# A change to a kernel

A Trainium2 kernel in raw Bass. Each change is traced through the code before it is run; then its result is given, and at the end why.

## The inputs

From the reference program:

~~~python
kernel_name = 'mk_metaformer_d1_conv_nchw128_r2_7d71d3'
_drawn_inputs = setup_inputs
def setup_inputs(seed: int=0):
    np.random.seed(seed)
    _w = jnp.asarray
    def _rec_inputs():
        import jax
        import jax.numpy as jnp
        _gk = jax.random.key(seed)
        x = 7.22e-05 + 1 * jax.random.normal(jax.random.fold_in(_gk, 1), (16, 64, 32, 32), jnp.float32)
        return x
    x = _rec_inputs()
    def _L0_conv_setup():
        import jax, jax.numpy as jnp
        import numpy as np
        from jax import lax
        def _conv2d_nchw(x, w, pad_h):
            return lax.conv_general_dilated(x, w, window_strides=(1, 1), padding=((pad_h, pad_h), (0, 0)), dimension_numbers=('NCHW', 'OIHW', 'NCHW'))
        key = jax.random.key(seed)
        ks = jax.random.split(key, 7)
        B, C, S, W = (16, 64, 32, 32)
        NH = 64
        return {'image': jax.random.normal(ks[0], (B, C, S, W), dtype=jnp.float32), 'w_itos': jax.random.normal(ks[1], (4 * NH, C, 3, 1), dtype=jnp.float32) * 0.05, 'b_itos': jax.random.normal(ks[2], (4 * NH,), dtype=jnp.float32) * 0.05, 'w_stos': jax.random.normal(ks[3], (4 * NH, NH, 3, 1), dtype=jnp.float32) * 0.05, 'b_stos': jax.random.normal(ks[4], (4 * NH,), dtype=jnp.float32) * 0.05, 'h0': jax.random.normal(ks[5], (NH, W, 1), dtype=jnp.float32), 'c0': jax.random.normal(ks[6], (NH, W, 1), dtype=jnp.float32)}
    _L0_conv_all = _L0_conv_setup()
    _L0_conv_in = {k: v for k, v in _L0_conv_all.items() if k in ('w_itos', 'b_itos', 'w_stos', 'b_stos', 'h0', 'c0')}
    del _L0_conv_all
    def _L0_ffn_setup():
        import jax, jax.numpy as jnp
        import numpy as np
        B, S, D, E, H, O, K = (256, 1024, 64, 32, 256, 64, 8)
        key = jax.random.key(seed)
        k0, k1, k2, k3 = jax.random.split(key, 4)
        x = jax.random.normal(k0, (B, S, D), dtype=jnp.float32)
        gate_w = jax.random.normal(k1, (E, D), dtype=jnp.float32) * (1.0 / np.sqrt(D))
        gate_b = jnp.zeros((E,), dtype=jnp.float32)
        weight1 = jax.random.uniform(k2, (E, D + 1, H), dtype=jnp.float32, minval=-1.0, maxval=1.0) * (1.0 / np.sqrt(D + 1))
        weight2 = jax.random.uniform(k3, (E, H + 1, O), dtype=jnp.float32, minval=-1.0, maxval=1.0) * (1.0 / np.sqrt(H + 1))
        return {'x': x, 'gate_w': gate_w, 'gate_b': gate_b, 'weight1': weight1, 'weight2': weight2}
    _L0_ffn_all = _L0_ffn_setup()
    _L0_ffn_in = {k: v for k, v in _L0_ffn_all.items() if k in ('gate_w', 'gate_b', 'weight1', 'weight2')}
    del _L0_ffn_all
    return {'x': x, 'L0_conv_w_itos': _L0_conv_in['w_itos'], 'L0_conv_b_itos': _L0_conv_in['b_itos'], 'L0_conv_w_stos': _L0_conv_in['w_stos'], 'L0_conv_b_stos': _L0_conv_in['b_stos'], 'L0_conv_h0': _L0_conv_in['h0'], 'L0_conv_c0': _L0_conv_in['c0'], 'L0_ffn_gate_w': _L0_ffn_in['gate_w'], 'L0_ffn_gate_b': _L0_ffn_in['gate_b'], 'L0_ffn_weight1': _L0_ffn_in['weight1'], 'L0_ffn_weight2': _L0_ffn_in['weight2']}
def setup_inputs(seed=0):
    import zlib
    import numpy as np
    out = dict(_drawn_inputs(seed))
    spreads = {'L0_ffn_gate_b': (0.0, 0.1)}
    factors = {'L0_conv_b_stos': 3.137,
     'L0_ffn_gate_w': 8.0,
     'L0_ffn_weight1': 8.0,
     'L0_ffn_weight2': 8.0}
    for name, (base, spread) in spreads.items():
        noise = np.random.default_rng([zlib.crc32(name.encode()), seed]).standard_normal(out[name].shape)
        drawn = base * np.exp(spread * noise) if base else spread * noise
        out[name] = jnp.asarray(drawn.astype(out[name].dtype))
    for name, factor in factors.items():
        out[name] = (out[name] * factor).astype(out[name].dtype)
    return out
~~~

## The kernel

This version passes the check below. Parts that the changes do not touch are left out, as marked.

~~~python
from contextlib import ExitStack
import concourse.bass as bass
from concourse import mybir
F32 = mybir.dt.float32
F16 = mybir.dt.float16
ACT = mybir.ActivationFunctionType
ALU = mybir.AluOpType
AX = mybir.AxisListType
B, C, S, W = 16, 64, 32, 32
E, K, H = 32, 8, 256
NB = B // 2
COLS = NB * W
RT = 4
TOK = RT * W
NT = S // RT
NG = NB // 2
QUAD = 4
GATES = 4 * C
GATE_ORDER = (3, 2, 0, 1)
PAD = W + 2
W_STACKS = ((1, 0, 0), (1, 1, 1), (1, 2, 2), (1, 0, 1), (0, 0, 0), (0, 1, 1), (0, 0, 1))
H_PARTS, H_PAIR, X_PARTS, X_PAIR = (0, 1, 2), 3, (4, 5), 6
H_STACKS, X_STACKS = range(4), range(4, 7)
EPS_CONV, EPS_FFN = 1e-6, 1e-5
EARLY = 6
YS = 4
DMA = 16
BN = 6
X_LOADS = ((0, 1), (1, 2), (2, 4), (4, 8))
AHEAD = 3
class Tile:
    def __init__(self, n, half, par):
        self.n, self.half, self.par = n, half, par
    def shift(self, d):
        p = self.par + d
        return Tile(self.n + d, self.half + p // 2, p % 2)
def known(v):
    return isinstance(v, int)
def wait(eng, sem, value):
    if not known(value) or value > 0:
        eng.wait_ge(sem, value)
def metaformer(nc, x, w_itos, b_itos, w_stos, b_stos, h0, c0, gate_w, gate_b, w1, w2, out, scratch0, scratch1):
    ctx = ExitStack()
    with ctx:
        def sb(name, shape, dt=F32):
            return ctx.enter_context(nc.sbuf_tensor(name, shape, dt))
        def sem(name):
            return ctx.enter_context(nc.semaphore(name))
# ... lines 49 to 64 left out
        b2 = sb("b2", [C, E])
        xc = sb("xc", [128, NB, NT, TOK])
        x_in = sb("x_in", [128, NB, TOK])
        st0 = sb("st0", [128, 2, B, BN])
        v0 = sb("v0", [128, 2, 4, B])
        r0 = sb("r0", [128, 2, B])
        r0t = sb("r0t", [B, 2, TOK])
        rb_xr = sb("rb_xr", [128, 2, NB * TOK])
        rb = rb_xr[:, 0, :].rearrange("p (b t) -> p b t", b=NB)
        xr = rb_xr[:, 1, :].rearrange("p (s b w) -> p s b w", s=RT, b=NB)
# ... lines 75 to 79 left out
        sg_o = sb("sg_o", [128, COLS])
        sg_f = sb("sg_f", [128, COLS])
        sg_i = sb("sg_i", [128, COLS])
        th_g = sb("th_g", [128, COLS])
        h32 = sb("h32", [128, 2, COLS])
        cell = sb("cell", [128, 2, COLS])
        fc = sb("fc", [128, COLS])
        ig = sb("ig", [128, COLS])
        x1t = sb("x1t", [128, 2, NB, TOK])
        xtok = sb("xtok", [128, NT, B, C])
        st1 = sb("st1", [128, B, BN])
        v1 = sb("v1", [128, 4, B])
        r1 = sb("r1", [128, B])
        r1t = sb("r1t", [B, TOK])
        rbf = sb("rbf", [128, NG, TOK])
        lgr = sb("lgr", [128, NG, TOK])
        lg = sb("lg", [128, NG, NT, TOK])
        cands = sb("cands", [128, NG, 2 * K])
        top = sb("top", [128, NG, K])
        top_e = sb("top_e", [128, NG, K])
        gb_max = sb("gb_max", [128, NG])
        gb_sub = sb("gb_sub", [128, NG])
        esum = sb("esum", [128, NG])
        rsum = sb("rsum", [128, NG])
        pooled = sg_o[:, :].rearrange("p (g c) -> p g c", c=C)
        pmean = sb("pmean", [128, NG])
        mask = sb("mask", [128, QUAD])
        rmask = sb("rmask", [128, NG, QUAD])
        tail_room = x_stks[:, :, :, :, :].rearrange("p a b c k -> p (a b c k)").bitcast(F32)
        unpicked = [tail_room[:, NT * TOK * g:NT * TOK * g + NT * TOK] for g in range(NG)]
        y = tail_room.rearrange("p (a k) -> p a k", a=YS)
        hid = xtok[:, 0:2, :, :].rearrange("p a b c -> p (a b c)").rearrange("p (q h) -> p q h", h=H)
        hid_t = rb_xr[:, :, :].rearrange("p a (q k j) -> p (a q) k j", k=2, j=128)
        pool_t = w_stack[0:C + 1, :, :, :].rearrange("p a n k -> p (a n k)")[:, 0:2 * B * E] \
            .rearrange("p (e i) -> p e i", e=E)
        o_img = h32[:, :, :].rearrange("p a k -> p (a k)")
        o_t = lgr[0:C, :, :].rearrange("p g (i e) -> p (g i) e", e=E)
        o_blk = x1t[:, 0, :, :].rearrange("p b k -> p (b k)").rearrange("p (g q c) -> p g q c", g=NG, q=QUAD)
        pick_t = x1t[:, :, :, :]
        psum = [ctx.enter_context(nc.psum_tensor(f"ps{i}", [128, 512], F32)) for i in range(8)]
        ps_of, ps_ig = psum[0:2], psum[2:4]
        ps_t = psum[4:6]
        ps_lg, ps_r = psum[6], psum[7]
        PICK_BANKS = psum[4:6] + psum[0:2]
        POOL_BANKS = psum[2:4] + psum[6:8]
        PT_BANK = psum[4]
        HID_BANKS = psum[0:2] + psum[4:6]
        HT_BANKS = psum[2:4] + psum[6:8]
        OT_BANKS = (psum[1], psum[4])
        OB_BANK = psum[5]
        Y_BANKS = psum[6:8] + psum[2:4] + psum[0:2] + psum[4:6]
        s_const = sem("s_const")
        s_const2 = sem("s_const2")
        s_wld = sem("s_wld")
        s_wld2 = sem("s_wld2")
        s_mask = sem("s_mask")
        s_wbias = sem("s_wbias")
        s_gws = sem("s_gws")
        s_gwt = sem("s_gwt")
        s_gwc = sem("s_gwc")
        s_lgr = sem("s_lgr")
        s_rsum = sem("s_rsum")
        s_wstep = sem("s_wstep")
        s_wt = sem("s_wt")
        s_whi = sem("s_whi")
        s_wlo = sem("s_wlo")
        s_whs = sem("s_whs")
        s_bld = sem("s_bld")
        s_bsum = sem("s_bsum")
        s_bt = sem("s_bt")
        s_warm = sem("s_warm")
        s_below = sem("s_below")
        s_w12 = sem("s_w12")
        s_zero = sem("s_zero")
        s_init = sem("s_init")
        s_x = [sem(f"s_xload{n}") for n in range(len(X_LOADS))]
        s_hpair = sem("s_hpair")
        s_p0t = sem("s_p0t")
        s_bn0 = sem("s_bn0")
        s_fin0 = sem("s_fin0")
# ... lines 160 to 189 left out
        s_xts = sem("s_xts")
        s_rb1 = sem("s_rb1")
        s_r1t = sem("s_r1t")
        s_r1c = sem("s_r1c")
        s_scr1 = sem("s_scr1")
        s_rbf = sem("s_rbf")
        s_lg = sem("s_lg")
        s_lgm = sem("s_lgm")
        s_lgm7 = sem("s_lgm7")
        s_early = sem("s_early")
        s_top = sem("s_top")
# ... lines 201 to 226 left out
        NSTK = 4
        def half(h):
            return slice(C * h, C * h + C)
        def hi_rows(h):
            return slice(C * h, C * h + C)
        def lo_rows(h):
            return slice(C * (1 - h), C * (1 - h) + C)
        block = ctx.enter_context(nc.Block())
        @block.sync
        def _(q):
            def load_x_in(t):
                q.wait_ge(s_p0t, 2 * t.n)
                for h in range(2):
                    q.dma_start(x_in[half(h), :, :], x_cm[h, :, :, bass.ds(t.n * TOK, TOK)]).then_inc(s_xin, DMA)
            def store_r0(t):
                q.wait_ge(s_r0c, t.n)
                q.dma_start(scratch0[t.par], r0t[:, t.par, :]).then_inc(s_scr0, DMA)
            def spread_r0(t):
                q.wait_ge(s_scr0, DMA * t.n)
                for h in range(2):
                    q.dma_start(rb[half(h), :, :], scratch0[t.par].rearrange("(b h) t -> h b t", h=2)[h]
                                .partition_broadcast(C)).then_inc(s_rb, DMA)
            def stack_x(t):
                for h in (1, 0):
                    q.wait_ge(s_xhi[h], t.n + 1)
                    hi = x_parts[t.par][h][hi_rows(h), :, :]
                    pair = x_pair[t.par][h]
                    q.dma_start(pair[0:C, 1:RT, :], hi[:, 0:RT - 1, :]).then_inc(s_stk, DMA)
                    q.dma_start(pair[C:2 * C, :, :], hi).then_inc(s_stk, DMA)
                for h in range(2):
                    q.dma_start(x_pair[1 - t.par][h][0:C, 0:1, :], x_parts[t.par][h][hi_rows(h), RT - 1:RT, :]) \
                        .then_inc(s_below, DMA)
            def spread_r1(t):
                q.wait_ge(s_r1c, t.n + 1)
                q.dma_start(scratch1[:, :], r1t[:, :]).then_inc(s_scr1, DMA)
                q.wait_ge(s_scr1, DMA * (t.n + 1))
                r_g = scratch1.rearrange("(g q) t -> q g t", q=QUAD)
                for k in range(QUAD):
                    q.dma_start(rbf[E * k:E * k + E, :, :], r_g[k].partition_broadcast(E)).then_inc(s_rbf, DMA)
            def keep_x1(t):
                q.wait_ge(s_x1, RT * (t.n + 1))
                q.dma_start(xc[:, :, bass.ds(t.n, 1), :], x1t[:, t.par, :, :].unsqueeze(2)).then_inc(s_x1f, DMA)
            def phase(t, first=False, left=AHEAD):
                if not first and left >= AHEAD:
                    load_x_in(t.shift(AHEAD))
                if not first:
                    keep_x1(t.shift(-1))
                if left > 0:
                    stack_x(t.shift(1))
                if left > 1:
                    store_r0(t.shift(2))
                    spread_r0(t.shift(2))
                if not first:
                    spread_r1(t.shift(-1))
            t0, t7 = Tile(0, 0, 0), Tile(NT - 1, (NT - 1) // 2, 1)
            def load_x(k):
                a, b = X_LOADS[k]
                for h in range(2):
                    q.dma_start(xc[half(h), :, a:b, :], x_cm[h, :, :, a * TOK:b * TOK]
                                .rearrange("c b (n t) -> c b n t", t=TOK)).then_inc(s_x[k], DMA)
            load_x(0)
            for a in range(2):
# ... lines 289 to 292 left out
            for h in range(2):
                q.dma_start(h32[half(h), 1, :].rearrange("p (b w) -> p b w", w=W),
                            h0.rearrange("c w one -> c one w").to_broadcast([C, NB, W])).then_inc(s_init, DMA)
                q.dma_start(cell[half(h), 0, :].rearrange("p (b w) -> p b w", w=W),
# ... lines 297 to 310 left out
            load_x(3)
            phase(t0, first=True)
            with q.Fori(0, (NT - 4) // 2) as k:
                t = Tile(2 * k + 1, k, 1)
                phase(t)
                phase(t.shift(1))
            for left in (2, 1, 0):
                phase(t7.shift(-left), left=left)
            keep_x1(t7)
            q.dma_start(w1s[:, :, :], w1.rearrange("e k h -> k e h")).then_inc(s_w12, DMA)
            for k in range(2):
# ... lines 322 to 330 left out
        def _(p):
# ... lines 332 to 345 left out
            def rsqrt0(t):
                p.wait_ge(s_fin0, 5 * (t.n + 1))
                if known(t.n) and t.n == 2:
                    p.wait_ge(s_xs, 2)
                elif not known(t.n) or t.n > 2:
                    p.wait_ge(s_r0t, t.n - 2)
                p.tensor_tensor(r0[:, t.par, :], v0[:, t.par, 1, :], pow_exp[:, :], ALU.pow).then_inc(s_r0, 1)
            def rsqrt1(t):
                p.wait_ge(s_fin1, 5 * (t.n + 1))
                p.tensor_tensor(r1[:, :], v1[:, 1, :], pow_exp[:, :], ALU.pow).then_inc(s_r1, 1)
            def scale_tokens(t):
                p.wait_ge(s_r1, t.n + 1)
                here = xtok[:, bass.ds(t.n, 1), :, :].rearrange("p t b c -> p (t b) c")
                p.tensor_tensor(here, here, r1[:, :].unsqueeze(2).to_broadcast([128, B, C]), ALU.mult) \
                    .then_inc(s_xts, 1)
            def residual(t, i):
                n = RT * t.n + i
                p.wait_ge(s_h32, n + 1)
                rows = slice(W * i, W * i + W)
                p.tensor_tensor(x1t[:, t.par, :, rows].unsqueeze(2), xc[:, :, bass.ds(t.n, 1), rows],
                                h32[:, i % 2, :].rearrange("p (b w) -> p b w", w=W).unsqueeze(2), ALU.add) \
                    .then_inc(s_x1, 1)
            def scale_logits(t):
                p.wait_ge(s_lgr, t.n + 1)
                p.wait_ge(s_rbf, QUAD * DMA * (t.n + 1))
                p.tensor_tensor(lg[:, :, bass.ds(t.n, 1), :], lgr[:, :, :].unsqueeze(2), rbf[:, :, :].unsqueeze(2),
                                ALU.mult).then_inc(s_lgm, 1)
            def scale_rows(t, before):
                p.wait_ge(s_rb, 2 * DMA * t.n)
                for h in range(2):
                    p.wait_ge(s_xlo[h], t.n)
                p.tensor_tensor(xr[:, :, :, :],
                                xc[:, :, 1:, :][:, :, bass.ds(before, 1), :]
                                .rearrange("p b n (s w) -> p (n s) b w", w=W),
                                rb[:, :, :].rearrange("p b (s w) -> p s b w", w=W), ALU.mult).then_inc(s_xr, 1)
            def lo_of_x(t):
                p.wait_ge(s_xhi[0], t.n + 1)
                p.tensor_tensor(x_parts[t.par][0][lo_rows(0), :, :],
                                xr[half(0), :, :, :].rearrange("p s b w -> p s (b w)"),
                                x_parts[t.par][0][hi_rows(0), :, :], ALU.subtract).then_inc(s_xlo[0], 1)
            def phase(t, first=False, left=AHEAD):
                if not first:
                    residual(t, 0)
                if left > 0:
                    scale_rows(t.shift(1), t.n)
                if left > 1:
                    rsqrt0(t.shift(2))
                if first:
                    residual(t, 0)
                residual(t, 1)
                if not first:
                    rsqrt1(t.shift(-1))
                if left > 0:
                    if first:
                        p.wait_ge(s_x1, 2)
                    else:
                        p.wait_ge(s_r1, t.n)
                    lo_of_x(t.shift(1))
                    p.wait_ge(s_xlo[0], t.n + 2)
                residual(t, 2)
                if not first and left > 0:
                    scale_tokens(t.shift(-1))
                residual(t, 3)
                if not first and left > 0:
                    p.wait_ge(s_x1f, DMA * t.n)
                    scale_logits(t.shift(-1))
            t0, t7 = Tile(0, 0, 0), Tile(NT - 1, (NT - 1) // 2, 1)
            rsqrt0(t0)
            p.wait_ge(s_bld, 4 * DMA)
# ... lines 415 to 421 left out
            p.wait_ge(s_const2, 2)
            phase(t0, first=True)
            p.wait_ge(s_x[-1], 2 * DMA)
            with p.Fori(0, (NT - 4) // 2) as k:
# ... lines 426 to 428 left out
            for left in (2, 1, 0):
                phase(t7.shift(-left), left=left)
            scale_tokens(t7.shift(-1))
            p.wait_ge(s_xts, NT - 1)
            rsqrt1(t7)
            scale_logits(t7.shift(-1))
            p.wait_ge(s_xtok, 2 * NT)
            scale_tokens(t7)
            p.wait_ge(s_unp, NG)
            tokens = lg[:, NG - 1, :, :].rearrange("p t k -> p (t k)")
            p.tensor_tensor(tokens, tokens, unpicked[NG - 1], ALU.subtract).then_inc(s_pick[NG - 1], 1)
        @block.scalar
        def _(a):
            def hi_of_x0():
                for h in (1, 0):
                    for k in range(2):
                        a.wait_ge(s_xst, k + 1)
                        ins = a.activation(x_parts[0][h][hi_rows(h), :, 4 * W * k:4 * W * k + 4 * W]
                                           .rearrange("p s (b w) -> p s b w", w=W),
                                           ps_t[k][half(h), :].rearrange("p (b s w) -> p s b w", s=RT, w=W), ACT.Copy)
                    ins.then_inc(s_xhi[h], 1)
            def hi_of_x(t):
                a.wait_ge(s_conv, RT * t.n - 3)
                for h in (1, 0):
                    a.wait_ge(s_xr, t.n)
                    a.activation(x_parts[t.par][h][hi_rows(h), :, :],
                                 xr[half(h), :, :, :].rearrange("p s b w -> p s (b w)"), ACT.Copy).then_inc(s_xhi[h], 1)
            def hi_part(n, slot, par):
                for h in range(2):
                    a.activation(h_stk[par][h][hi_rows(h), :, 1:W + 1],
                                 h32[half(h), slot, :].rearrange("p (b w) -> p b w", w=W), ACT.Copy) \
                        .then_inc(s_hhi, 1)
            def step(t, i, between=None, final=False):
                n, par = RT * t.n + i, i % 2
                a.wait_ge(s_gof, n + 1)
                wait(a, s_h32, n)
                a.activation(sg_o[:, :], ps_of[par][:, 0:COLS], ACT.Sigmoid, bias=bias[:, 3:4]).then_inc(s_so, 1)
                if final:
                    return
                wait(a, s_cell, n)
                a.activation(sg_f[:, :], ps_of[par][:, COLS:2 * COLS], ACT.Sigmoid, bias=bias[:, 2:3]) \
                    .then_inc(s_sf, 1)
                a.wait_ge(s_h32, n + 1)
                hi_part(n, par, 1 - par)
                if between:
                    keep_tokens(between)
                a.wait_ge(s_gig, n + 1)
                a.activation(sg_i[:, :], ps_ig[par][:, 0:COLS], ACT.Sigmoid, bias=bias[:, 0:1]).then_inc(s_ig, 1)
                a.activation(th_g[:, :], ps_ig[par][:, COLS:2 * COLS], ACT.Tanh, bias=bias[:, 1:2]) \
                    .then_inc(s_ig, 1)
            def keep_tokens(t):
                for k in range(2):
                    a.wait_ge(s_ft, 2 * t.n + k + 1)
                    a.activation(xtok[:, bass.ds(t.n, 1), 8 * k:8 * k + 8, :].rearrange("p t b c -> p t (b c)"),
                                 ps_t[k][:, :].unsqueeze(1), ACT.Copy).then_inc(s_xtok, 1)
            def keep_r0t(t):
                a.wait_ge(s_r0t, t.n)
                if not known(t.n) or t.n > 2:
                    a.wait_ge(s_scr0, DMA * (t.n - 2))
                a.activation(r0t[:, t.par, :], ps_r[0:B, 0:TOK], ACT.Copy).then_inc(s_r0c, 1)
            def keep_r1t(t):
                a.wait_ge(s_r1t, t.n + 1)
                a.activation(r1t[:, :], ps_r[0:B, 0:TOK], ACT.Copy).then_inc(s_r1c, 1)
            def keep_logits(t):
                a.wait_ge(s_lg, t.n + 1)
                a.activation(lgr[:, :, :].rearrange("p g t -> p (g t)"), ps_lg[:, :], ACT.Copy).then_inc(s_lgr, 1)
            def phase(t, first=False, left=AHEAD):
                step(t, 0, between=None if first else t.shift(-1))
                if left > 0:
                    hi_of_x(t.shift(1))
                step(t, 1)
                if left > 1:
                    keep_r0t(t.shift(2))
                step(t, 2)
                if not first and left > 0:
                    keep_r1t(t.shift(-1))
                if not first:
                    keep_logits(t.shift(-1))
                step(t, 3, final=left == 0)
                if left == 0:
                    keep_r1t(t.shift(-1))
            t0, t7 = Tile(0, 0, 0), Tile(NT - 1, (NT - 1) // 2, 1)
            a.wait_ge(s_mask, QUAD * QUAD)
            a.activation(pmean[:, :], mask[:, :], ACT.Sigmoid).then_inc(s_warm, 1)
            a.wait_ge(s_wld, 4 * DMA)
            for n in H_STACKS:
                for d, tap in enumerate(W_STACKS[n][1:]):
                    a.activation(w_stack[:, :, n, C * d:C * d + C], w_rows[:, :, 1, tap:3 * C:3], ACT.Copy) \
                        .then_inc(s_whs, 1)
            def hi_of_weights(n):
                a.wait_ge(s_wt, min(n // 2 * 2 + 2, len(W_STACKS)))
                a.activation(w_hi[:, n, :], psum[n // 2][:, GATES * (n % 2):GATES * (n % 2) + GATES], ACT.Copy) \
                    .then_inc(s_whi, 1)
            for n in H_STACKS:
                hi_of_weights(n)
            a.wait_ge(s_init, 4 * DMA)
            a.wait_ge(s_const, 11)
            hi_part(-1, 1, 0)
            hi_of_x0()
            for n in X_STACKS:
                hi_of_weights(n)
            keep_r0t(t0.shift(1))
            a.wait_ge(s_bt, 1)
            a.activation(bias[:, :], ps_lg[:, 448:452], ACT.Copy).then_inc(s_wbias, 1)
            a.wait_ge(s_wbias, 1)
            phase(t0, first=True)
            with a.Fori(0, (NT - 4) // 2) as k:
                t = Tile(2 * k + 1, k, 1)
                phase(t)
                phase(t.shift(1))
            for left in (2, 1, 0):
                phase(t7.shift(-left), left=left)
            a.wait_ge(s_bn1, NT + 1)
            keep_tokens(t7)
            a.wait_ge(s_lgm, NT - 1)
            keep_logits(t7)
            def exponentials(g):
                a.wait_ge(s_sub, 2 * g + 2)
                tokens = lg[:, g, :, :].rearrange("p t k -> p (t k)")
                a.activation(tokens, tokens, ACT.Exp, bias=gb_sub[:, g:g + 1], accum_out=esum[:, g:g + 1]) \
                    .then_inc(s_exp, 1)
                a.activation(top_e[:, g, :], top[:, g, :], ACT.Exp, bias=gb_sub[:, g:g + 1]).then_inc(s_exp, 1)
            def keep_picks(g):
                if g == 0:
                    a.wait_ge(s_x1f, DMA * NT)
                if g > 1:
                    a.wait_ge(s_pool, g - 1)
                for k in range(2):
                    a.wait_ge(s_pt, 2 * g + k + 1)
                    a.activation(pick_t[:, g % 2, 4 * k:4 * k + 4, :].rearrange("p t e -> p (t e)"),
                                 PICK_BANKS[2 * (g % 2) + k][:, :], ACT.Copy).then_inc(s_ptm, 1)
            exponentials(0)
            exponentials(1)
            keep_picks(0)
            exponentials(2)
            keep_picks(1)
            exponentials(3)
            keep_picks(2)
            keep_picks(3)
            a.wait_ge(s_po, 1)
            a.wait_ge(s_const2, 2)
            a.activation(pool_t[0:C, :, 0:B], PT_BANK[0:C, :].rearrange("p (i e) -> p e i", e=E), ACT.Copy) \
                .then_inc(s_pot, 1)
            for k in range(4):
                a.wait_ge(s_hid, k + 1)
                a.activation(hid[:, 2 * k:2 * k + 2, :].rearrange("p q h -> p (q h)"), HID_BANKS[k][:, :], ACT.Gelu) \
                    .then_inc(s_gelu, 1)
            a.wait_ge(s_oi, 1)
            a.activation(o_img[:, :], psum[0][:, :], ACT.Copy).then_inc(s_oie, 1)
        @block.vector
        def _(v):
            def variances(t, st, var, s_bn, count, s_fin, eps):
                v.wait_ge(s_bn, count)
                v.tensor_tensor(var[:, 0, :], st[:, :, 1], st[:, :, 4], ALU.subtract).then_inc(s_fin, 1)
                v.tensor_scalar(var[:, 1, :], st[:, :, 2], 1.0 / C, eps, ALU.mult, ALU.add).then_inc(s_fin, 1)
                v.wait_ge(s_fin, 5 * t.n + 2)
                v.scalar_tensor_tensor(var[:, 2, :], var[:, 0, :], 0.25, var[:, 0, :], ALU.mult, ALU.mult) \
                    .then_inc(s_fin, 1)
                v.scalar_tensor_tensor(var[:, 3, :], st[:, :, 5], 1.0 / C, var[:, 1, :], ALU.mult, ALU.add) \
                    .then_inc(s_fin, 1)
                v.wait_ge(s_fin, 5 * t.n + 4)
                v.tensor_tensor(var[:, 1, :], var[:, 2, :], var[:, 3, :], ALU.add).then_inc(s_fin, 1)
            def stats0(t, banks, k):
                if k == 0 and (not known(t.n) or t.n > 1):
                    v.wait_ge(s_r0, t.n - 1)
                v.wait_ge(s_p0t, 2 * t.n + k + 1)
                for b in range(8):
                    ins = v.bn_stats(st0[:, t.par, 8 * k + b, :], banks[k][:, C * b:C * b + C])
                ins.then_inc(s_bn0, 1)
            def variances0(t):
                variances(t, st0[:, t.par, :, :], v0[:, t.par, :, :], s_bn0, 2 * t.n + 2, s_fin0, EPS_CONV)
            def scale_tokens0():
                v.wait_ge(s_r0, 1)
                for k in range(2):
                    v.tensor_tensor(xtok[:, 0, 8 * k:8 * k + 8, :], ps_t[k][:, :].rearrange("p (b c) -> p b c", c=C),
                                    r0[:, 0, 8 * k:8 * k + 8].unsqueeze(2).to_broadcast([128, 8, C]), ALU.mult) \
                        .then_inc(s_xs, 1)
            def lo_of_x0():
                for h in (1, 0):
                    v.wait_ge(s_xhi[h], 1)
                    for k in range(2):
                        cols = slice(4 * W * k, 4 * W * k + 4 * W)
                        ins = v.tensor_tensor(x_parts[0][h][lo_rows(h), :, cols].rearrange("p s (b w) -> p s b w", w=W),
                                              ps_t[k][half(h), :].rearrange("p (b s w) -> p s b w", s=RT, w=W),
                                              x_parts[0][h][hi_rows(h), :, cols]
                                              .rearrange("p s (b w) -> p s b w", w=W), ALU.subtract)
                    ins.then_inc(s_xlo[h], 1)
            def lo_of_x(t):
                v.wait_ge(s_xhi[1], t.n + 1)
                v.tensor_tensor(x_parts[t.par][1][lo_rows(1), :, :],
                                xr[half(1), :, :, :].rearrange("p s b w -> p s (b w)"),
                                x_parts[t.par][1][hi_rows(1), :, :], ALU.subtract).then_inc(s_xlo[1], 1)
            def lo_part(n, slot, par):
                for h in range(2):
                    v.wait_ge(s_hhi, 2 * (n + 1) + h + 1)
                    v.tensor_tensor(h_stk[par][h][lo_rows(h), :, 1:W + 1],
                                    h32[half(h), slot, :].rearrange("p (b w) -> p b w", w=W),
                                    h_stk[par][h][hi_rows(h), :, 1:W + 1], ALU.subtract).then_inc(s_hlo, 1)
                for h in range(2):
                    hi = h_stk[par][h][hi_rows(h), :, 1:W + 1]
                    v.tensor_copy(h_pair[par][h][0:C, :, 1:W + 1], hi).then_inc(s_hpair, 1)
                    v.tensor_copy(h_pair[par][h][C:2 * C, :, 0:W], hi).then_inc(s_hpair, 1)
            def step(t, i, final=False):
                n, par = RT * t.n + i, i % 2
                v.wait_ge(s_so, n + 1)
                wait(v, s_cell, n)
                if not (known(t.n) and n < 2):
                    v.wait_ge(s_x1, n - 1)
                v.tensor_tensor(h32[:, par, :], cell[:, par, :], sg_o[:, :], ALU.mult).then_inc(s_h32, 1)
                if final:
                    return
                lo_part(n, par, 1 - par)
                v.wait_ge(s_sf, n + 1)
                v.tensor_tensor(fc[:, :], sg_f[:, :], cell[:, par, :], ALU.mult).then_inc(s_prod, 1)
                v.wait_ge(s_ig, 2 * n + 2)
                v.tensor_tensor(ig[:, :], sg_i[:, :], th_g[:, :], ALU.mult).then_inc(s_prod, 1)
                v.wait_ge(s_prod, 2 * n + 2)
                v.tensor_tensor(cell[:, 1 - par, :], fc[:, :], ig[:, :], ALU.add).then_inc(s_cell, 1)
            def best_early(g):
                v.wait_ge(s_lgm, EARLY)
                v.max(cands[:, g, 0:K], lg[:, g, 0:EARLY, :].rearrange("p t k -> p (t k)")).then_inc(s_early, 1)
            def stats1(t):
                v.wait_ge(s_xtok, 2 * t.n + 2)
                for b in range(B):
                    ins = v.bn_stats(st1[:, b, :], xtok[:, bass.ds(t.n, 1), b, :].rearrange("p t c -> p (t c)"))
                ins.then_inc(s_bn1, 1)
            def variances1(t):
                variances(t, st1, v1, s_bn1, t.n + 1, s_fin1, EPS_FFN)
            def phase(t, first=False, left=AHEAD):
                ahead = t.shift(AHEAD)
                for i in range(RT):
                    step(t, i, final=left == 0 and i == RT - 1)
                    if left == 0 and i > 0:
                        for g in ((0,), (1,), (2, 3))[i - 1]:
                            best_early(g)
                    if i == 0 and first:
                        center_gate()
                    if i == 2 and first:
                        keep_gate()
                    if i == 0 and not first:
                        stats1(t.shift(-1))
                    if i == (1 if left >= AHEAD else 0) and not first:
                        variances1(t.shift(-1))
                    if i == 1 and left > 0:
                        lo_of_x(t.shift(1))
                    if i == 2 and left >= AHEAD:
                        stats0(ahead, ps_t, 0)
                    if i == 3 and left >= AHEAD:
                        stats0(ahead, ps_t, 1)
                        variances0(ahead)
            t0, t7 = Tile(0, 0, 0), Tile(NT - 1, (NT - 1) // 2, 1)
            for k in range(QUAD):
                for q in range(QUAD):
                    v.memset(mask[E * k:E * k + E, q:q + 1], float(k == q)).then_inc(s_mask, 1)
            for t, banks in ((t0, ps_t), (t0.shift(1), psum[6:8])):
                stats0(t, banks, 0)
                stats0(t, banks, 1)
                variances0(t)
            scale_tokens0()
            v.wait_ge(s_wld, 4 * DMA)
            for m in range(2):
                v.tensor_reduce(w_mean[:, m, :], w_rows[:, m, 0, :].rearrange("p (c k) -> p k c", k=3)[:, 0:2, :],
                                AX.X, ALU.add).then_inc(s_wstep, 1)
            v.wait_ge(s_wstep, 2)
            v.tensor_scalar(w_mean[:, :, :], w_mean[:, :, :], 1.0 / C, None, ALU.mult).then_inc(s_wstep, 1)
            v.wait_ge(s_wstep, 3)
            for n in X_STACKS:
                for d, tap in enumerate(W_STACKS[n][1:]):
                    v.tensor_tensor(w_stack[:, :, n, C * d:C * d + C], w_rows[:, :, 0, tap:3 * C:3],
                                    w_mean[:, :, tap:tap + 1].to_broadcast([128, 2, C]), ALU.subtract) \
                        .then_inc(s_wstep, 1)
            def lo_of_weights(n):
                v.wait_ge(s_whi, min(n // 2 * 2 + 2, len(W_STACKS)))
                v.tensor_tensor(w_lo[:, n, :], psum[n // 2][:, GATES * (n % 2):GATES * (n % 2) + GATES],
                                w_hi[:, n, :], ALU.subtract).then_inc(s_wlo, 1)
            v.wait_ge(s_init, 4 * DMA)
# ... lines 705 to 707 left out
                lo_of_weights(n)
            for n in X_STACKS:
                lo_of_weights(n)
            stats0(t0.shift(2), ps_t, 0)
            stats0(t0.shift(2), ps_t, 1)
            variances0(t0.shift(2))
            def center_gate():
                v.wait_ge(s_wld2, (2 + QUAD + 1) * DMA)
                v.tensor_reduce(gw_mean[:, :], gw_rows[:, :], AX.X, ALU.add).then_inc(s_gws, 1)
                v.wait_ge(s_gws, 1)
                v.tensor_scalar(gw_mean[:, :], gw_mean[:, :], 1.0 / C, None, ALU.mult).then_inc(s_gws, 1)
                v.wait_ge(s_gws, 2)
                for h in range(2):
                    blk = gw_rows[E * h:E * h + E, C * h:C * h + C]
                    v.tensor_scalar(blk, blk, gw_mean[E * h:E * h + E, :], None, ALU.subtract).then_inc(s_gws, 1)
            def keep_gate():
                v.wait_ge(s_gwt, 1)
                v.tensor_copy(gw[:, :], ps_lg[:, 256:256 + 2 * E]).then_inc(s_gwc, 1)
                v.tensor_copy(b2[:, :], ps_lg[0:C, 384:384 + E]).then_inc(s_gwc, 1)
            phase(t0, first=True)
            with v.Fori(0, (NT - 4) // 2) as k:
                t = Tile(2 * k + 1, k, 1)
                phase(t)
                phase(t.shift(1))
            for left in (2, 1, 0):
                phase(t7.shift(-left), left=left)
            for k in range(2):
                v.wait_ge(s_ft, 2 * NT - 1 + k)
                for b in range(8):
                    ins = v.bn_stats(st1[:, 8 * k + b, :], ps_t[k][:, C * b:C * b + C])
                ins.then_inc(s_bn1, 1)
            variances(t7, st1, v1, s_bn1, NT + 1, s_fin1, EPS_FFN)
            def tokens(g):
                return lg[:, g, :, :].rearrange("p t k -> p (t k)")
            def best(g):
                v.max(cands[:, g, K:2 * K], lg[:, g, EARLY:NT, :].rearrange("p t k -> p (t k)")).then_inc(s_top, 1)
                v.wait_ge(s_top, 2 * g + 1)
                v.max(top[:, g, :], cands[:, g, :]).then_inc(s_top, 1)
                v.wait_ge(s_top, 2 * g + 2)
                v.tensor_tensor(gb_max[:, g:g + 1], top[:, g, 0:1], gbias[:, :], ALU.add).then_inc(s_sub, 1)
                v.wait_ge(s_sub, 2 * g + 1)
                v.tensor_tensor(gb_sub[:, g:g + 1], gbias[:, :], gb_max[:, g:g + 1], ALU.subtract).then_inc(s_sub, 1)
            def pick(g):
                v.wait_ge(s_exp, 2 * g + 2)
                v.match_replace(unpicked[g], top_e[:, g, :], tokens(g), 0.0).then_inc(s_unp, 1)
                v.reciprocal(rsum[:, g:g + 1], esum[:, g:g + 1]).then_inc(s_rsum, 1)
            def keep_picked(g):
                v.wait_ge(s_unp, g + 1)
                v.tensor_tensor(tokens(g), tokens(g), unpicked[g], ALU.subtract).then_inc(s_pick[g], 1)
            v.wait_ge(s_lgr, NT)
            v.wait_ge(s_rb1, 1)
            v.tensor_tensor(lg[:, :, NT - 1, :], lgr[:, :, :], psum[0][:, :].rearrange("p (g t) -> p g t", t=TOK),
                            ALU.mult).then_inc(s_lgm7, 1)
            v.wait_ge(s_lgm7, 1)
            v.wait_ge(s_lgm, NT - 1)
            v.wait_ge(s_early, NG)
            best(0)
            best(1)
            pick(0)
            keep_picked(0)
            pick(1)
            keep_picked(1)
            best(2)
            best(3)
            pick(2)
            keep_picked(2)
            pick(3)
            v.wait_ge(s_rsum, NG)
            v.wait_ge(s_mask, QUAD * QUAD)
            v.tensor_tensor(rmask[:, :, :], rsum[:, :].unsqueeze(2).to_broadcast([128, NG, QUAD]),
                            mask[:, :].unsqueeze(1).to_broadcast([128, NG, QUAD]), ALU.mult).then_inc(s_rsum, 1)
            for g in range(NG):
                v.wait_ge(s_pool, g + 1)
                v.tensor_scalar(pooled[:, g, :], POOL_BANKS[g][:, 0:C], rsum[:, g:g + 1], None, ALU.mult).then_inc(s_pe, 1)
                v.wait_ge(s_pe, 3 * g + 1)
                v.tensor_reduce(pmean[:, g:g + 1], pooled[:, g, :], AX.X, ALU.add).then_inc(s_pe, 1)
                v.wait_ge(s_pe, 3 * g + 2)
                v.scalar_tensor_tensor(pooled[:, g, :], pmean[:, g:g + 1].to_broadcast([128, C]), -1.0 / C,
                                       pooled[:, g, :], ALU.mult, ALU.add).then_inc(s_pe, 1)
            for k in range(4):
                v.wait_ge(s_ht, k + 1)
                v.tensor_copy(hid_t[:, 2 * k:2 * k + 2, :, :].rearrange("p q k j -> p (q k j)"), HT_BANKS[k][:, :]) \
                    .then_inc(s_hte, 1)
            for m in range(2):
                v.wait_ge(s_o, m + 1)
                v.tensor_tensor(o_t[:, :, B * m:B * m + B].rearrange("p i (q j) -> p i q j", j=QUAD),
                                OT_BANKS[m][0:C, :].rearrange("p (q j i) -> p i q j", q=4, j=QUAD)[:, 0:B, :, :],
                                b2[:, B * m:B * m + B].rearrange("p (q j) -> p q j", j=QUAD).unsqueeze(1)
                                .to_broadcast([C, B, 4, QUAD]), ALU.add).then_inc(s_oe, 1)
            v.wait_ge(s_ot, 1)
            v.wait_ge(s_rsum, NG + 1)
            for g in range(NG):
                v.tensor_tensor(o_blk[:, g, :, :], OB_BANK[:, C * g:C * g + C].unsqueeze(1).to_broadcast([128, QUAD, C]),
                                rmask[:, g, :].unsqueeze(2).to_broadcast([128, QUAD, C]), ALU.mult).then_inc(s_ob, 1)
            for n in range(2 * NB):
                b, k = n // 2, n % 2
# ... lines 804 to 809 left out
        def _(pe):
            def turn(out_, in_, rows):
                return pe.transpose(out_, in_, ident[0:rows, 0:rows])
# ... lines 813 to 854 left out
            def turn_in(banks, image):
                for k in range(2):
                    for b in range(4):
                        ins = turn(banks[k][:, 128 * b:128 * b + 128], image(4 * k + b), 128)
                    ins.then_inc(s_p0t, 1)
            def turn_r0(t):
                pe.wait_ge(s_r0, t.n + 1)
                turn(ps_r[0:B, 0:TOK], r0[:, t.par, :], 128).then_inc(s_r0t, 1)
            def turn_x1(t, stats):
                pe.wait_ge(s_x1, RT * (t.n + 1))
                for k in range(2):
                    if k == 1:
                        pe.wait_ge(s_bn0, stats)
                    for b in range(4):
                        ins = turn(ps_t[k][:, 128 * b:128 * b + 128], x1t[:, t.par, 4 * k + b, :], 128)
                    ins.then_inc(s_ft, 1)
            def logits(t):
                for g in range(NG):
                    for j in range(2):
                        ins = pe.matmul(ps_lg[C * j:C * j + C, TOK * g:TOK * g + TOK], gw[:, :],
                                        x1t[:, t.par, 2 * g + j, :], start=g == 0, stop=g == NG - 1)
                ins.then_inc(s_lg, 1)
            def turn_r1(t):
                pe.wait_ge(s_r1, t.n + 1)
                turn(ps_r[0:B, 0:TOK], r1[:, :], 128).then_inc(s_r1t, 1)
            def phase(t, first=False, left=AHEAD):
                for i in range(RT):
                    conv_state(t, i, between=None if first or i else (t.shift(-1), 2 * NT if left < 2 else 2 * t.n + 6),
                               gates=1 if left == 0 and i == RT - 1 else 4)
                    if i == 2 and left >= AHEAD:
                        if first:
                            pe.wait_ge(s_bn0, 2 * AHEAD)
                            turn_in(ps_t, lambda b: xc[:, b, AHEAD, :])
                        else:
                            pe.wait_ge(s_xtok, 2 * t.n)
                            pe.wait_ge(s_xin, 2 * DMA * t.n)
                            turn_in(ps_t, lambda b: x_in[:, b, :])
                    if i == 1 and not first:
                        logits(t.shift(-1))
                    if i < RT - 1:
                        conv_rows(t, i + 1, gates=1 if left == 0 and i == RT - 2 else 4)
                    elif left > 0:
                        conv_rows(t.shift(1), 0)
                    if i == 1 and left > 1:
                        turn_r0(t.shift(2))
                    if i == 1 and first:
                        pe.wait_ge(s_gws, 4)
                        turn(ps_lg[:, 256:256 + 2 * E], gw_rows[:, :], 2 * E)
                        turn(ps_lg[0:C, 384:384 + E], b2_rows[:, :], E).then_inc(s_gwt, 1)
                    if i == 3 and first:
                        pe.wait_ge(s_gwc, 2)
                    if i == (2 if left > 0 else 3) and not first:
                        if left > 1:
                            pe.wait_ge(s_r0c, t.n + 2)
                        turn_r1(t.shift(-1))
            t0, t7 = Tile(0, 0, 0), Tile(NT - 1, (NT - 1) // 2, 1)
            pe.wait_ge(s_const, 2)
            pe.wait_ge(s_x[0], 2 * DMA)
            turn_in(ps_t, lambda b: xc[:, b, 0, :])
            pe.wait_ge(s_x[1], 2 * DMA)
            turn_in(psum[6:8], lambda b: xc[:, b, 1, :])
            def turn_weights(n):
                for m in range(2):
                    ins = turn(psum[n // 2][:, GATES * (n % 2) + 128 * m:][:, 0:128], w_stack[:, m, n, :], 128)
                ins.then_inc(s_wt, 1)
            for n in H_STACKS:
                pe.wait_ge(s_whs, 2 * n + 2)
                turn_weights(n)
            for k in range(2):
                pe.wait_ge(s_xs, k + 1)
                for b in range(4):
                    ins = turn(ps_t[k][:, 128 * b:128 * b + 128],
                               xtok[:, 0, 8 * k + 2 * b:8 * k + 2 * b + 2, :].rearrange("p b c -> p (b c)"), 128)
                ins.then_inc(s_xst, 1)
            for n in X_STACKS:
                pe.wait_ge(s_wstep, 3 + 2 * (n - X_STACKS[0] + 1))
                turn_weights(n)
            turn_r0(t0.shift(1))
            pe.wait_ge(s_bsum, 1)
            turn(ps_lg[:, 448:452], b_rows[:, 0, :], 4).then_inc(s_bt, 1)
            pe.wait_ge(s_xlo[0], 1)
            pe.wait_ge(s_x[2], 2 * DMA)
            turn_in(ps_t, lambda b: xc[:, b, 2, :])
            pe.wait_ge(s_const, 15)
            pe.wait_ge(s_wlo, len(W_STACKS))
            conv_rows(t0, 0)
            phase(t0, first=True)
            with pe.Fori(0, (NT - 4) // 2) as k:
                t = Tile(2 * k + 1, k, 1)
                phase(t)
                phase(t.shift(1))
            for left in (2, 1, 0):
                phase(t7.shift(-left), left=left)
            turn_x1(t7, 2 * NT)
            logits(t7)
            pe.wait_ge(s_r1, NT)
            for g in range(NG):
                for q in range(QUAD):
                    ins = pe.matmul(psum[0][E * q:E * q + E, TOK * g:TOK * g + TOK],
                                    r1[:, QUAD * g + q:QUAD * g + q + 1].to_broadcast([128, E]), ident[:, :],
                                    start=g == 0, stop=g == NG - 1)
            ins.then_inc(s_rb1, 1)
            def turn_picks(g):
                pe.wait_ge(s_pick[g], 1)
                wait(pe, s_ptm, 2 * (g - 1))
                for k in range(2):
                    for m in range(4):
                        ins = turn(PICK_BANKS[2 * (g % 2) + k][:, 128 * m:128 * m + 128], lg[:, g, 4 * k + m, :], 128)
                    ins.then_inc(s_pt, 1)
            def pool(g):
                pe.wait_ge(s_ptm, 2 * g + 2)
                pe.wait_ge(s_xts, NT)
                for m in range(NT):
                    for k in range(QUAD):
                        ins = pe.matmul(POOL_BANKS[g][E * k:E * k + E, 0:C], pick_t[:, g % 2, m, E * k:E * k + E],
                                        xtok[:, m, QUAD * g + k, :], start=m == 0,
                                        stop=m == NT - 1)
                ins.then_inc(s_pool, 1)
            turn_picks(0)
            for g in range(NG):
                if g + 1 < NG:
                    turn_picks(g + 1)
                pool(g)
            for g in range(NG):
                pe.wait_ge(s_pe, 3 * g + 3)
                ins = turn(PT_BANK[0:C, 128 * g:128 * g + 128], pooled[:, g, :], 128)
            ins.then_inc(s_po, 1)
            pe.wait_ge(s_w12, 3 * DMA)
            pe.wait_ge(s_pot, 1)
            for k in range(4):
                for m in range(2):
                    for j in range(QUAD):
                        e = QUAD * (2 * k + m) + j
                        ins = pe.matmul(HID_BANKS[k][E * j:E * j + E, H * m:H * m + H], pool_t[:, e, :], w1s[:, e, :],
                                        start=m == 0, stop=m == 1)
                ins.then_inc(s_hid, 1)
            for k in range(4):
# ... lines 992 to 996 left out
            for q in range(E // QUAD):
                if q % 2 == 0:
                    pe.wait_ge(s_hte, q // 2 + 1)
                for k in range(2):
                    for j in range(QUAD):
                        ins = pe.matmul(psum[0][E * j:E * j + E, C * q:C * q + C], hid_t[:, q, k, E * j:E * j + E],
                                        w2s[:, k, QUAD * q + j, :], start=q + k == 0,
                                        stop=q == E // QUAD - 1 and k == 1)
# ... lines 1005 to 1015 left out
            for n in range(2 * NB):
# ... lines 1017 to 1022 left out
                pe.matmul(Y_BANKS[n % 8][:, :], o_blk[:, g, 2 * j:2 * j + 2, :].rearrange("p h c -> p (h c)"),
                          lg[:, g, 4 * k:4 * k + 4, :].rearrange("p t k -> p (t k)"),
                          start=True, stop=True).then_inc(s_y, 1)
_INS = ["x", "L0_conv_w_itos", "L0_conv_b_itos", "L0_conv_w_stos", "L0_conv_b_stos", "L0_conv_h0", "L0_conv_c0",
        "L0_ffn_gate_w", "L0_ffn_gate_b", "L0_ffn_weight1", "L0_ffn_weight2"]
def kernel(**inputs):
# ... lines 1029 to 1033 left out
    for name in _INS:
        a = np.ascontiguousarray(inputs[name])
        arrays[f"in_{name}"] = a
        args.append(nc.dram_tensor(f"in_{name}", a.shape, F32, kind="ExternalInput").ap())
    args.append(nc.dram_tensor("out", (B, C, S, W), F32, kind="ExternalOutput").ap())
    args.append(nc.dram_tensor("scratch0", (2, B, TOK), F32, kind="Internal").ap())
    args.append(nc.dram_tensor("scratch1", (B, TOK), F32, kind="Internal").ap())
# ... lines 1041 to 1044 left out
~~~

## The check

Each version is built for the chip and then run in the instruction-level simulator with its race detector on. The run must end, and the outputs must be finite and agree with the reference within bounds. A version can fail by a data race, a semaphore race, a deadlock, NaN or inf, wrong values, a read of memory that it has not written, or a refusal by the build. The simulator fills memory that was never written with NaN and refuses most reads of bytes that still belong to an earlier tile. The race detector takes semaphore waits and drains, with what follows from them, as order. Queue order serves between TensorE's matmuls and transposes, except in the row-tile case below; on another engine it does not order a compute instruction's write after an earlier compute instruction's read, whatever the distance. It also counts as data races, when nothing orders them, two engines on one PSUM bank and 32-partition quadrant, reads included; two matmuls from different row tiles of one tiling mode into one bank and quadrant; and two Pool instructions in which different Q7 cores both read or both write the same 16 partitions, the cores being counted from each operand's start partition. A wait on an engine's compute instruction covers its earlier compute instructions. Most reads of SBUF or PSUM bytes last written under another tensor's name are refused, padding included.

## Change 1, to the kernel above

~~~diff
--- before.py
+++ after.py
@@ -112,6 +112,7 @@
         hid_t = rb_xr[:, :, :].rearrange("p a (q k j) -> p (a q) k j", k=2, j=128)
         pool_t = w_stack[0:C + 1, :, :, :].rearrange("p a n k -> p (a n k)")[:, 0:2 * B * E] \
             .rearrange("p (e i) -> p e i", e=E)
+        lgr_last = h32[:, :, :].rearrange("p a (g t) -> p (a g) t", t=TOK)
         o_img = h32[:, :, :].rearrange("p a k -> p (a k)")
         o_t = lgr[0:C, :, :].rearrange("p g (i e) -> p (g i) e", e=E)
         o_blk = x1t[:, 0, :, :].rearrange("p b k -> p (b k)").rearrange("p (g q c) -> p g q c", g=NG, q=QUAD)
@@ -121,7 +122,8 @@
         ps_t = psum[4:6]
         ps_lg, ps_r = psum[6], psum[7]
         PICK_BANKS = psum[4:6] + psum[0:2]
-        POOL_BANKS = psum[2:4] + psum[6:8]
+        RB_BANKS = psum[0], psum[1], psum[3], psum[7]
+        POOL_BANKS = psum[2], psum[6], psum[3], psum[7]
         PT_BANK = psum[4]
         HID_BANKS = psum[0:2] + psum[4:6]
         HT_BANKS = psum[2:4] + psum[6:8]
@@ -540,8 +542,8 @@
                 phase(t7.shift(-left), left=left)
             a.wait_ge(s_bn1, NT + 1)
             keep_tokens(t7)
-            a.wait_ge(s_lgm, NT - 1)
-            keep_logits(t7)
+            a.wait_ge(s_lg, NT)
+            a.activation(lgr_last.rearrange("p g t -> p (g t)"), ps_lg[:, :], ACT.Copy).then_inc(s_lgr, 1)
             def exponentials(g):
                 a.wait_ge(s_sub, 2 * g + 2)
                 tokens = lg[:, g, :, :].rearrange("p t k -> p (t k)")
@@ -658,8 +660,8 @@
                 ahead = t.shift(AHEAD)
                 for i in range(RT):
                     step(t, i, final=left == 0 and i == RT - 1)
-                    if left == 0 and i > 0:
-                        for g in ((0,), (1,), (2, 3))[i - 1]:
+                    if left == 0:
+                        for g in ((), (0, 1), (), (2, 3))[i]:
                             best_early(g)
                     if i == 0 and first:
                         center_gate()
@@ -740,6 +742,10 @@
             def tokens(g):
                 return lg[:, g, :, :].rearrange("p t k -> p (t k)")
             def best(g):
+                v.wait_ge(s_rb1, g + 1)
+                v.tensor_tensor(lg[:, g, NT - 1, :], lgr_last[:, g, :], RB_BANKS[g][:, 0:TOK], ALU.mult) \
+                    .then_inc(s_lgm7, 1)
+                v.wait_ge(s_lgm7, g + 1)
                 v.max(cands[:, g, K:2 * K], lg[:, g, EARLY:NT, :].rearrange("p t k -> p (t k)")).then_inc(s_top, 1)
                 v.wait_ge(s_top, 2 * g + 1)
                 v.max(top[:, g, :], cands[:, g, :]).then_inc(s_top, 1)
@@ -755,10 +761,6 @@
                 v.wait_ge(s_unp, g + 1)
                 v.tensor_tensor(tokens(g), tokens(g), unpicked[g], ALU.subtract).then_inc(s_pick[g], 1)
             v.wait_ge(s_lgr, NT)
-            v.wait_ge(s_rb1, 1)
-            v.tensor_tensor(lg[:, :, NT - 1, :], lgr[:, :, :], psum[0][:, :].rearrange("p (g t) -> p g t", t=TOK),
-                            ALU.mult).then_inc(s_lgm7, 1)
-            v.wait_ge(s_lgm7, 1)
             v.wait_ge(s_lgm, NT - 1)
             v.wait_ge(s_early, NG)
             best(0)
@@ -947,13 +949,14 @@
                 phase(t7.shift(-left), left=left)
             turn_x1(t7, 2 * NT)
             logits(t7)
+            pe.wait_ge(s_r1c, NT - 1)
             pe.wait_ge(s_r1, NT)
             for g in range(NG):
                 for q in range(QUAD):
-                    ins = pe.matmul(psum[0][E * q:E * q + E, TOK * g:TOK * g + TOK],
+                    ins = pe.matmul(RB_BANKS[g][E * q:E * q + E, 0:TOK],
                                     r1[:, QUAD * g + q:QUAD * g + q + 1].to_broadcast([128, E]), ident[:, :],
-                                    start=g == 0, stop=g == NG - 1)
-            ins.then_inc(s_rb1, 1)
+                                    start=True, stop=True)
+                ins.then_inc(s_rb1, 1)
             def turn_picks(g):
                 pe.wait_ge(s_pick[g], 1)
                 wait(pe, s_ptm, 2 * (g - 1))
~~~

### Trace

1. Hunks in order.
 - `lgr_last` is a new view of `h32`, regrouped to [128, 4, 128].
 - `RB_BANKS` is new: banks 0, 1, 3, 7. `POOL_BANKS` goes from 2, 3, 6, 7 to 2, 6, 3, 7.
 - Scalar: the last `keep_logits(t7)` and its `a.wait_ge(s_lgm, NT - 1)` give way to a wait on `s_lg` and a copy of `ps_lg` into `lgr_last`, incrementing `s_lgr`.
 - Vector: early maxima in the last phase run at i = 1 for (0, 1) and at i = 3 for (2, 3).
 - Vector: `best(g)` now waits on `s_rb1`, multiplies one group, increments `s_lgm7` and waits on it. The single four-group multiply is gone.
 - PE: adds `pe.wait_ge(s_r1c, NT - 1)`, gives each group its own bank, uses start/stop True and makes one `s_rb1` increment per group.

2. Shapes. `h32` is [128, 2, 256]. "p a (g t) -> p (a g) t" with t=128 gives strides 256 and 128 for a and g, which merge into four rows of 128. The flattened copy is [128, 512] against `ps_lg[:, :]` of 512 fp32. In `best(g)` the three operands are `lg[:, g, 7, :]`, `lgr_last[:, g, :]` and `RB_BANKS[g][:, 0:TOK]`, each [128, 128]. The Vector engine may take at most one PSUM tensor input, and only one is in PSUM. Legal.

3. Are all accesses to `h32` finished when Scalar overwrites it?
 - The last writer is Vector step n = 31 (slot 1), incrementing `s_h32` to 32.
 - Pool's `residual(t7, 3)` waits for 32, reads slot 1 and takes `s_x1` to 32; `residual(t7, 2)` read slot 0 before it.
 - PE's `turn_x1(t7)` waits `s_x1 >= 32`, then `logits(t7)` takes `s_lg` to 8, which Scalar awaits.
 - Vector's `lo_part(30)` reads slot 0 ahead of its n = 31 multiply, so that completion covers it.
 - Scalar's own last read is `hi_part` at n = 30. Queue order alone would not cover a write after a read there, but Vector's `lo_part` waits on `s_hhi` for those copies and then produces `s_h32` = 32. The chain returns to Scalar through Pool, PE and `s_lg`.
 Every old reader of `h32` is ordered.

4. What did the removed `s_lgm` wait protect? It kept the last copy from overwriting `lgr` while Pool's `scale_logits(t6)` read it. The copy no longer touches `lgr`. The next writer of `lgr` is Vector through `o_t`, after its own `v.wait_ge(s_lgm, NT - 1)` and `v.wait_ge(s_lgr, NT)`. Scalar's later in-place `Exp` on `lg` needs `s_sub`, which Vector raises only after the `s_lgm` wait. No orphan remains.

5. Count `s_lgr`: phases 1 to 7 keep t0 to t6, seven increments, and the new copy makes 8 = NT. Pool's wait for 7 could now see 8 sooner, but both increments come from Scalar in sequence, and 7 still means that t6 is kept. Not a semaphore race.

6. Early maxima. `v.wait_ge(s_lgm, EARLY)` needs 6. Pool scales t0 to t5 in phases 1 to 6 (left > 0), so 6 arrives at the end of phase 6. The old code also waited for it at i = 1 of phase 7. Nothing in phase 6 of Pool depends on Vector steps 29 and later. All four groups are done once each, so `s_early` reaches 4. The i = 0 entry is empty.

7. PE's new wait on `s_r1c` for 7. Scalar's `keep_r1t` runs for t0 to t5 in phases 1 to 6 and for t6 after the final step of phase 7: seven in all. The t6 copy needs `s_r1t` = 7, from `turn_r1` at i = 3 of PE's phase 7, ahead of the new wait. Reachable, no cycle. It closes the read of `ps_r` (bank 7) before group 3 is written there.

8. Other broadcast banks, before PE writes them.
 - Bank 0: Scalar last reads it at n = 30.
 - Bank 1: Scalar's final sigmoid at n = 31 raises `s_so`; Vector, Pool and `s_x1` then lead to PE.
 - Bank 3 (`ps_ig[1]`): last read at n = 29, as the final step returns before the i and g gates.
 All precede the `s_x1` wait. The four q matmuls write four different quadrants of one bank, so start=True in each clears only its own. The contraction spans all 128 rows, hence no differing row tiles among them. The conv matmuls that wrote banks 0, 1 and 3 are in `conv_rows` and `conv_state`, partly left out; on printed lines, `turn_x1` and `logits` sit between them on PE.

9. Does Vector's read of a broadcast bank meet a PE write? For g = 0 it waits `s_rb1 >= 1` and reads bank 0 while PE may be writing banks 1, 3 and 7: different banks. Group 3 is read after `s_rb1 >= 4`. PE completes matmuls in order, so each increment on q = 3 covers the others. The increments total 4.

10. Next overwrites.
 - `turn_picks(1)` writes banks 0 and 1 after `s_pick[1]`. Vector raises that in `keep_picked(1)`, behind `best(0)` and `best(1)`.
 - `pool(0)` writes bank 2, last read by Scalar at n = 30.
 - `pool(1)` writes bank 6, read by Scalar's new `ps_lg` copy. It waits `s_ptm >= 4`, incremented by later Scalar instructions that cover that copy.
 - `pool(2)` writes bank 3, read in `best(2)`. `turn_picks(2)` and `turn_picks(3)` stand before it, with `s_pick[2]` raised after `best(3)`.
 - `pool(3)` writes bank 7, read in `best(3)`; the same wait closes it.
 With the old order, `pool(1)` would have used bank 3; its turn follows `turn_picks(2)` as well, so the permutation is not what safety hangs on.

11. Pool results: Vector reads `POOL_BANKS[g]` by the same list PE writes. While PE works on g+1 the bank differs. The later `HT_BANKS` reuse 2, 3, 6, 7 after PE's `s_pe` waits up to 12, which cover all four reads.

12. Inside `best(g)`: the multiply writes `lg[:, g, 7, :]`, then `v.wait_ge(s_lgm7, g + 1)` precedes the max over tiles 6 and 7. Tile 6 comes from Pool under `s_lgm` = 7. The candidates' first half is covered by `s_early`. Earlier Vector reads of `lg` cover tiles 0 to 5 only, so the write has no unordered earlier reader.

13. End of life of `lgr_last`: Scalar writes `o_img` over it after `s_oi`, which PE raises after pooling and the FFN, well after `best(3)` through `s_pick`. The `s_oi` line itself is left out, but its matmuls follow the `s_pe` waits. Values: group g holds the same logits times the same broadcast reciprocals, so the arithmetic is unchanged.

14. Weighing. No fault was found. The riskiest new access is Scalar's write over `h32`, closed by `a.wait_ge(s_lg, NT)`; the second is group 3's write to bank 7, closed by `pe.wait_ge(s_r1c, NT - 1)`. Unseen users of `s_rb1` or `POOL_BANKS` are the remaining doubt. The version is expected to pass.

Verdict before the run: it passes the check (chance of passing: 94 in 100).

### Result

The version passed the check.

## Why change 1 passed

A near version failed with a data race:

~~~text
PsumBankConflict: PSUM bank conflict (core 0): PE WRITE(ps7) and the earlier Activation READ(ps7) both use PSUM bank 7, partitions 0-31, and nothing orders them: the earlier instruction is Activation instruction #259 and engine PE is only synchronized with Activation instructions through #258.
Prior Instruction I-1077 : ACT Activation wait:S[s_r1t]>=7 out=[dt.float32@r1t_set:[[128, 16], [1, 128]]] in=[dt.float32@ps7_set:[[512, 16], [1, 128]], 0, 1, 0] func=ActivationFunctionType.Copy  update:S[s_r1c]++1
[cut]
~~~

From that version to this one:

~~~diff
--- before.py
+++ after.py
@@ -950,4 +950,5 @@
             turn_x1(t7, 2 * NT)
             logits(t7)
+            pe.wait_ge(s_r1c, NT - 1)
             pe.wait_ge(s_r1, NT)
             for g in range(NG):
~~~

The easiest break is PE's new write of group 3 into `psum[7]`. That bank is also `ps_r`, which Scalar's last `keep_r1t` copies into `r1t`. The near version lacks `pe.wait_ge(s_r1c, NT - 1)`. Its message names a PE write of ps7 against the Activation read that waits `s_r1t>=7` and increments `s_r1c`. It also says that PE is synchronized only through Activation #258, one short of #259. Likely #258 is the final sigmoid: its `s_so` increment reaches PE through `s_h32` and `s_x1`. `keep_r1t(t6)` follows that sigmoid, and `s_r1 >= NT` comes from Pool by way of Vector's statistics, so neither covers the copy. The added wait for 7 can be met only by that seventh copy.

The deciding rule is in the message and the check: nothing may leave a PE write and a Scalar read of one bank and quadrant unordered. The PSUM page of the Trainium skill gives the same hazard on the chip, as a collision when they overlap; the near version on a chip is not run. In the kernel before the change, the broadcast went to `psum[0]`, and bank 7 was next written by `pool(3)`, behind `s_pick` and `s_ptm`.

The write over `h32` holds through `s_h32`, `s_x1` and `s_lg`.

The trace in hindsight. The forecast was right. Step 7 decided it: it counts seven `s_r1c` increments and ties the wait to the `ps_r` read, as the near version confirms. Step 12 is false in "Earlier Vector reads of `lg` cover tiles 0 to 5 only": `best(0)` reads tiles 6 and 7 of group 0 before `best(1)` writes. Only within group g are the earlier Vector reads limited to tiles 0 to 5, which is enough for the conclusion. Step 8 leaned on `conv_rows` and `conv_state`, which it calls partly left out although only their calls are printed and no line of their definitions is, and step 13 on the left-out `s_oi` increment. The pass settles, for the simulator, the doubt about unseen users of `s_rb1` and `POOL_BANKS`.

To carry over. When a matmul result is moved to another PSUM bank, find the last reader of that bank on every other engine, and check that the writer's waits reach that very instruction and not just the one before it on its queue.
